# A change to a kernel

A Trainium2 kernel in raw Bass. Each change is traced through the code before it is run; then its result is given, and at the end why.

## The inputs

From the reference program:

~~~python
kernel_name = 'mk_early_fusion_d1_tok_img768_r4_32d4cd'
~~~

The reference program's inputs, by name, type and shape:

~~~text
x: float32 [8, 3, 64, 64]
txt: float32 [8, 128, 192]
L0_tok_W0: float32 [64, 48]
L0_tok_b0: float32 [64]
L0_tok_W1: float32 [64, 192]
L0_tok_b1: float32 [64]
L0_tok_W2: float32 [64, 768]
L0_tok_b2: float32 [64]
L0_tok_Wf: float32 [192, 192]
L0_tok_bf: float32 [192]
L0_tok_idx0: int32 [4096]
L0_tok_idx1: int32 [1024]
L0_tok_idx2: int32 [256]
L0_attn_w_qkv: float32 [12, 3, 192, 64]
L0_attn_w_o: float32 [768, 192]
L0_ffn_Wr: float32 [8, 192]
L0_ffn_Wi: float32 [8, 768, 192]
L0_ffn_bi: float32 [8, 768]
L0_ffn_Wo: float32 [8, 192, 768]
L0_ffn_bo: float32 [8, 192]
~~~

## The kernel

This version passes the check below. Parts that the changes do not touch are left out, as marked.

~~~python
from contextlib import ExitStack
import numpy as np
import concourse.bass as bass
from concourse import mybir
F32 = mybir.dt.float32
F32R = mybir.dt.float32r
I32 = mybir.dt.int32
U32 = mybir.dt.uint32
ALU = mybir.AluOpType
ACT = mybir.ActivationFunctionType
AX_X = mybir.AxisListType.X
# ... lines 12 to 17 stand in the diff
D = 192
KH = D // 2
MT = SEQ // P
NT = B * MT
NTOK = NT * P
HEADS, DH = 12, 64
NPAIR = HEADS // 2
DI = HEADS * DH
EMB = 64
E = 8
# ... lines 28 to 30 left out
REGION = NTOK + P
NBLK = 2 * NT + E
NBLK_LOADED = NBLK + 4
SPARE = NBLK_LOADED - 2 * NT
SLOTS = E * REGION + SPARE * P
ROW = D + 2
EPS = 1e-5
PRIMED = 1
class FillCount:
    def __init__(self, engine, free=None):
        self.engine, self.free = engine, free
        self.n, self.step_start, self.before, self.batch_first = [0, 0], [0, 0], None, None
    def enter_loop(self):
        self.before, self.n = self.n, [0, 0]
    def leave_loop(self):
        self.n = [self.before[j] + (B - 1) * self.n[j] for j in range(2)]
        self.before = None
    def count(self, j, b, n, per_batch):
        return n if self.before is None else (b - 1) * per_batch[j] + self.before[j] + n
    def done(self, j, b):
        return self.count(j, b, self.n[j], self.per_batch)
    def next(self, j, b):
        self.engine.wait_ge(self.free[j], self.done(j, b) + PRIMED)
        self.n[j] += 1
        return j
    def settled(self, b):
        for j in range(2):
            self.engine.wait_ge(self.free[j], self.done(j, b) + PRIMED)
    def settled_before_step(self, b):
        for j in range(2):
            self.engine.wait_ge(self.free[j], self.count(j, b, self.step_start[j], self.per_batch) + PRIMED)
    per_batch = (14, 13)
# ... lines 63 to 70 stand in the diff
    def sem(name):
        return ctx.enter_context(nc.semaphore(name))
    with ctx:
        h = sb(ctx, "h", [P, NT + MT, D])
        wi = sb(ctx, "wi", [KH + 1, 2, E * F])
        ident = sb(ctx, "ident", [P, P])
        tri = sb(ctx, "tri", [P, P])
        ones = sb(ctx, "ones", [P, P])
        wr = sb(ctx, "wr", [KH, 2, E])
        epsc = sb(ctx, "epsc", [P, 1])
        stats = sb(ctx, "stats", [P, NT + MT, 6])
        mv = sb(ctx, "mv", [P, NT + MT, 2])
        rstd = sb(ctx, "rstd", [P, NT + MT])
# ... lines 84 to 106 stand in the diff
        ya = sb(tk, "ya", [P, B * TOK_IMG])
# ... lines 108 to 128 stand in the diff
        pT = sb(at, "pT", [P, MT, SEQ])
# ... lines 130 to 162 stand in the diff
        bo_bc = sb(mo, "bo_bc", [P, E * D])
        xr = [sb(mo, f"xr{u}", [P, ROW]) for u in range(2)]
        dst = [sb(mo, f"dst{u}", [P, 2]) for u in range(2)]
        dst_next = [sb(mo, f"dst_next{u}", [P, 2]) for u in range(2)]
        xT = [sb(mo, f"xT{u}", [KH + 1, 2, P]) for u in range(2)]
        hs = sb(mo, "hs", [P, F])
        hT = sb(mo, "hT", [P, FT, P])
# ... lines 170 to 181 stand in the diff
        a_xn = sem("batch_normalised")
        x_full = [sem("projection0_ready"), sem("projection1_ready")]
        x_hi = [sem("projection0_high_part_ready"), sem("projection1_high_part_ready")]
        w_split, w_high = sem("attention_weights_split"), sem("attention_weights_high_parts")
        x_free = [sem("projection0_copied"), sem("projection1_copied")]
        s_full, s_max, exp_done = sem("scores_ready"), sem("max_ready"), [sem(f"exp_done{m}") for m in range(MT)]
        r_ready, p_ready, p_free = sem("sum_inverted"), sem("probs_ready"), [sem("probs0_used"), sem("probs1_used")]
        t_full, t_free = sem("probs_transposed"), [sem("transpose0_copied"), sem("transpose1_copied")]
        o_full, o_free = sem("head_pair_ready"), sem("head_pair_copied")
        h_done = sem("attention_added")
        r_ln, r_copy, r_gap, r_exp, r_masks, r_slot, r_free, r_end, r_blk = map(sem, (
            "router_input_ready", "routed_rows_copied", "logit_gap_ready", "gap_exp_ready", "choice_masks_ready",
            "slots_ready", "routed_rows_free", "pad_slots_ready", "block_experts_ready"))
        r_chain = sem("router_dve_step")
        s_scat, s_pads = sem("rows_scattered"), sem("padding_scattered")
        s_rconst, s_rpad = sem("router_constants_loaded"), sem("padding_rows_loaded")
        b_load = [sem("block_loaded0"), sem("block_loaded1")]
        b_x, b_xev, b_h, b_g, b_t, b_tev, b_y, b_yev, b_yw = map(sem, (
            "block_transposed", "block_transpose_copied", "hidden_ready", "gelu_done", "hidden_transposed",
            "hidden_transpose_copied", "expert_out_ready", "expert_bias_added", "expert_out_weighted"))
        b_addr, b_dst = sem("next_addresses_copied"), sem("addresses_ready")
        y_free = [sem("result0_free"), sem("result1_free")]
        b_scat = [sem("result_scattered0"), sem("result_scattered1")]
        z_load = [sem("results_loaded0"), sem("results_loaded1")]
        z_chain, z_sum, z_out = sem("first_result_added"), sem("output_tile_ready"), sem("output_stored")
        primed = [*x_free, *exp_done, *p_free, *t_free, o_free, r_free, b_xev, b_tev, b_yev, *y_free]
        block = ctx.enter_context(nc.Block())
        h_flat = h[:].rearrange("p t d -> p (t d)")
        def staged(kt, part):
            if kt == 0:
                return oT[0:KH, 2 * part:2 * part + 2, :].rearrange("p a b -> p (a b)")
# ... lines 213 to 223 stand in the diff
                sp.dma_start(dst_[:], src).then_inc(s_tokw, 16)
            sp.dma_start(wfa[:], WfT[0:P, :]).then_inc(s_tokw, 16)
            sp.dma_start(wfb[:], WfT[P:D, :]).then_inc(s_tokw, 16)
            sp.dma_start(bca[0:EMB, :], b0).then_inc(s_tokw, 16)
# ... lines 228 to 250 stand in the diff
            def first_slot(n):
                return sp.value_load(brow[0:1, bass.ds(n, 1)], min_val=0, max_val=SLOTS - P)
            for u in range(2):
                sp.dma_start(xr[u][:], xg[bass.ds(first_slot(u), P), :]).then_inc(b_load[u], 16)
            with sp.Fori(0, NBLK // 2) as i:
                for u in range(2):
# ... lines 257 to 259 left out
                    sp.dma_start(xr[u][:], xg[bass.ds(slot, P), :]).then_inc(b_load[u], 16)
# ... lines 261 to 264 left out
            for b in range(B):
# ... lines 266 to 268 left out
                for c in range(2):
                    src = z[c * NTOK + b * SEQ:c * NTOK + (b + 1) * SEQ, :].rearrange("(m p) d -> p m d", p=P)
                    sp.dma_start(zc[c][b % 2][:], src).then_inc(z_load[b % 2], 16)
# ... lines 272 to 277 left out
        @block.gpsimd
        def _(pool):
            for s in primed:
                pool.sem_inc(s, PRIMED)
# ... lines 282 to 299 stand in the diff
                    pool.memset(kz[i][0][s][DH:P, :].bitcast(F32), 0.0).then_inc(s_setup, 1)
                    pool.memset(kz[i][1][s][0:DH, :].bitcast(F32), 0.0).then_inc(s_setup, 1)
            def scatter_rows(r):
                pool.wait_ge(r_copy, r + 1)
                pool.wait_ge(r_slot, r + 1)
                pool.nop(nofuse=True)
                for c in range(2):
                    for m in range(MT):
                        pool.indirect_dma_start(out=xg, out_offset=bass.IndirectOffsetOnAxis(ap=sloti[:, c, m:m + 1], axis=0),
                                                in_=rows[c][:, m, :], in_offset=None).then_inc(s_scat, 16)
                pool.wait_ge(s_scat, 16 * 2 * MT * (r + 1) if isinstance(r, int) else r * (16 * 2 * MT) + 16 * 2 * MT)
                pool.sem_inc(r_free, 1)
# ... lines 312 to 322 stand in the diff
            with pool.Fori(0, NBLK // 2) as i:
                for u in range(2):
                    pool.wait_ge(b_yw, 2 * i + u + 1)
                    pool.nop(nofuse=True)
                    pool.indirect_dma_start(out=z, out_offset=bass.IndirectOffsetOnAxis(ap=dst[u][:, 0:1].bitcast(I32), axis=0),
                                            in_=yv[u][:], in_offset=None).then_inc(b_scat[u], 16)
                    pool.wait_ge(b_scat[u], 16 * (i + 1))
                    pool.sem_inc(y_free[u], 1)
# ... lines 331 to 383 stand in the diff
                last.then_inc(t_pe, 1)
                k += 1
            for b in range(0, B, 2):
                start_product(k)
                for j in range(2):
                    last = pe.matmul(bank[k % 4][0:EMB, j * TOK_IMG:(j + 1) * TOK_IMG],
# ... lines 390 to 399 stand in the diff
                    k += 1
            PB = [bank[0], bank[1]]
# ... lines 402 to 408 stand in the diff
            fills = FillCount(pe, x_free)
            def split_product(o, lhsT, rhs, kts):
                steps_ = [(kt, a, c) for kt in range(kts) for a, c in PARTS]
                for i, (kt, a, c) in enumerate(steps_):
                    last = pe.matmul(o, lhsT(kt, a), rhs(kt, c), start=i == 0, stop=i == len(steps_) - 1)
                return last
            def transpose_tokens(b, nth):
                pe.wait_ge(a_xn, nth + 1)
                for kt in range(2):
                    o = PB[fills.next(kt, b)]
                    for m in range(MT):
                        last = pe.transpose(o[0:KH, m * P:(m + 1) * P], xnb[:, m, kt * KH:(kt + 1) * KH], ident[:])
                    last.then_inc(x_full[kt], 1)
            def values(b, m, j):
                o = PB[fills.next(j, b)]
                c0 = 2 * DI + j * 384
                split_product(o[:, 0:384], lambda kt, a: xb[a][:, kt, m * P:(m + 1) * P],
                              lambda kt, c: wq[c][:, kt, c0:c0 + 384], 2).then_inc(x_full[j], 1)
# ... lines 427 to 455 left out
            def route_rank(b, r):
# ... lines 457 to 459 left out
                pe.matmul(o[:, E * MT:2 * E * MT], ones[:], msum[:], start=True, stop=True).then_inc(x_full[1], 1)
# ... lines 461 to 494 left out
            def batch(b, route):
                for n in range(HEADS):
# ... lines 497 to 506 left out
                    if n % 2 == 0:
                        pe.wait_ge(o_free, b * NPAIR + p + PRIMED)
# ... lines 509 to 522 left out
                pe.wait_ge(o_free, b * NPAIR + NPAIR + PRIMED)
# ... lines 524 to 555 left out
            pe.wait_ge(s_moew, 64)
            pe.wait_ge(s_setup, 13)
# ... lines 558 to 561 left out
            with pe.Fori(0, NBLK // 2) as i:
                ex = [expert_of_block(2 * i + u) for u in range(3)]
                for u in range(2):
                    n = 2 * i + u
                    for f in range(2):
                        pe.wait_ge(b_g, 2 * n + f + 1)
                        pe.wait_ge(b_tev, 2 * n + PRIMED)
                        for j in range(3):
                            last = pe.transpose(TT[f][:, j * P:(j + 1) * P], hs[:, (3 * f + j) * P:(3 * f + j + 1) * P], ident[:])
# ... lines 571 to 574 left out
                    for j in range(FT):
                        if j % 3 == 0:
                            pe.wait_ge(b_tev, 2 * n + j // 3 + 1 + PRIMED)
                        last = pe.matmul(YB[u][:, 0:D], hT[:, j, :], wo2[:, bass.ds(ex[u] * FT + j, 1), :].rearrange("p o d -> p (o d)"),
# ... lines 579 to 581 left out
        def _(act):
            def tok_copy(k, out_, in_, bias=None):
                act.wait_ge(t_pe, k + 1)
                act.wait_ge(t_ev, k)
                if bias is None:
# ... lines 587 to 624 stand in the diff
                seen.n[j] += 1
            def tokens(b):
                for kt in range(2):
                    full(kt, b)
                    act.activation(xb[0][:, kt, :], bank[kt][0:KH, 0:SEQ], ACT.Copy).then_inc(x_hi[kt], 1)
            def values(b, m, j):
                if j == 0:
                    full(0, b)
                    act.activation(v[:, m, 0:384], bank[0][:, 0:384], ACT.Copy).then_inc(x_free[0], 1)
                else:
                    seen.n[1] += 1
            def projected(b, p, j):
                full(j, b)
                if j == 0:
                    act.activation(qT[p % 2][0][:], bank[0][:, 0:SEQ], ACT.Copy, scale=DH ** -0.5).then_inc(x_hi[0], 1)
                else:
                    act.activation(kz[p % 2][0][0][0:DH, :], bank[1][0:DH, 0:SEQ], ACT.Copy)
                    act.activation(kz[p % 2][1][0][DH:P, :], bank[1][DH:P, 0:SEQ], ACT.Copy).then_inc(x_hi[1], 1)
            def logits_copied(b):
                full(0, b)
                act.activation(logits[:].rearrange("p t e -> p (t e)"), bank[0][:, 0:MT * E], ACT.Copy).then_inc(x_free[0], 1)
            def ranks_copied(b):
                full(1, b)
                act.activation(rank[:].rearrange("p a n -> p (a n)"), bank[1][:, 0:2 * E * MT], ACT.Copy).then_inc(x_free[1], 1)
            def route_transposed(b, kt):
                full(kt, b)
                act.activation(xt[:, kt, :], bank[kt][0:KH, 0:SEQ], ACT.Copy).then_inc(x_free[kt], 1)
# ... lines 652 to 685 left out
            def copy_rows(r):
                act.wait_ge(r_ln, r + 1)
                act.activation(rows[1][:, :, 0:D], rows[0][:, :, 0:D], ACT.Copy).then_inc(r_copy, 1)
            def gap_exp(r):
                act.wait_ge(r_gap, r + 1)
                act.activation(wts[:, 1, :], wts[:, 0, :], ACT.Exp).then_inc(r_exp, 1)
            def batch(b, route):
                for n in range(HEADS):
                    act.wait_ge(p_free[(n + 1) % 2], b * (HEADS // 2) + (n + 1) // 2 + PRIMED)
                    for j in range(2):
                        e = n * MT + j
                        act.wait_ge(t_full, b * HEADS * MT + e + 1)
                        act.activation(pT[:, j, :], bank[5 + e % 2][:, 0:SEQ], ACT.Copy).then_inc(t_free[e % 2], 1)
# ... lines 699 to 725 left out
            with act.Fori(0, NBLK // 2) as i:
                for u in range(2):
                    for f in range(2):
                        act.wait_ge(b_h, 4 * i + 2 * u + f + 3)
# ... lines 730 to 769 stand in the diff
                dve.wait_ge(x_hi[j], highs.done(j, b) + 1)
                highs.n[j] += 1
                seen.n[j] += 1
            def full(j, b):
                dve.wait_ge(x_full[j], seen.done(j, b) + 1)
                seen.n[j] += 1
            def normalised(nth):
                for m in range(MT):
                    t = nth * MT + m
                    last = dve.tensor_scalar(xnb[:, m, :], h_flat[:, bass.ds(t * D, D)], mv[:, bass.ds(t, 1), 0:1].rearrange("p o d -> p (o d)"),
                                             rstd[:, bass.ds(t, 1)], ALU.subtract, ALU.mult)
                last.then_inc(a_xn, 1)
            def tokens(b):
                for kt in range(2):
                    high(kt, b)
                    dve.tensor_tensor(xb[1][:, kt, :], bank[kt][0:KH, 0:SEQ], xb[0][:, kt, :].bitcast(F32), ALU.subtract).then_inc(x_free[kt], 1)
# ... lines 786 to 802 left out
            def step(instruction, r, last=False):
                steps[0] += 1
                instruction.then_inc(r_chain, 1)
                dve.wait_ge(r_chain, r * STEPS + steps[0])
            v_, y, q = (rs[:, i, :] for i in range(3))
            def route_norm(b, r):
                steps[0] = 0
                for j in range(2):
                    dve.wait_ge(x_free[j], seen.done(j, b) + PRIMED)
# ... lines 812 to 837 left out
            def route_choose(b, r):
                seen.n[0] += 1
                dve.wait_ge(x_free[0], seen.done(0, b) + PRIMED)
# ... lines 841 to 848 left out
            def route_masks(r):
                dve.tensor_tensor(wts[:, 0, :], mx8[:, :, 1], mx8[:, :, 0], ALU.subtract).then_inc(r_gap, 1)
# ... lines 851 to 856 left out
                dve.tensor_tensor(msum[:], m01[:, 0].rearrange("p e t -> p (e t)"), m01[:, 1].rearrange("p e t -> p (e t)"), ALU.add).then_inc(r_masks, 1)
# ... lines 858 to 865 left out
            def route_slots(b, r):
                seen.n[1] += 1
                dve.wait_ge(x_free[1], seen.done(1, b) + PRIMED)
# ... lines 869 to 881 left out
                dve.tensor_copy(sloti[:], slotf[:]).then_inc(r_slot, 1)
# ... lines 883 to 915 left out
            def row_max(b, n, m):
                dve.wait_ge(s_full, b * HEADS * MT + n * MT + m + 1)
                dve.tensor_reduce(nmax[:, n % 2, m:m + 1], bank[2 + m][:, 0:SEQ], AX_X, ALU.max, negate=True).then_inc(s_max, 1)
            def pair_copied(b, p):
                dve.wait_ge(o_full, b * NPAIR + p + 1)
                dve.tensor_copy(oT[:, p, :], bank[7][:, 0:SEQ]).then_inc(o_free, 1)
            def normalise(b, n):
                for m in range(MT):
                    dve.wait_ge(exp_done[m], b * HEADS + n + 1 + PRIMED)
                dve.reciprocal(rinv[:, n % 2, :], rsum[:, n % 2, :]).then_inc(r_ready, 1)
# ... lines 926 to 935 left out
            projected(0, 0, 1)
            projected(0, 1, 0)
            projected(0, 1, 1)
# ... lines 939 to 945 stand in the diff
                    for m in range(MT):
                        row_max(b, n + 1, m)
                    if n % 2 == 0 and n > 0:
# ... lines 949 to 955 left out
                    dve.tensor_copy(pT[:, 2, :], bank[5 + e % 2][:, 0:SEQ]).then_inc(t_free[e % 2], 1)
# ... lines 957 to 959 left out
                pair_copied(b, NPAIR - 1)
# ... lines 961 to 965 left out
                for m in range(MT):
                    full(m % 2, b)
                    t = b * MT + m
                    dst_ = h_flat[:, bass.ds(t * D, D)]
                    dve.tensor_tensor(dst_, dst_, bank[m % 2][:, 0:D], ALU.add).then_inc(x_free[m % 2], 1)
# ... lines 971 to 983 left out
            dve.engine_nop().then_inc(h_done, B * MT)
# ... lines 985 to 988 left out
            route_rows(r)
            seen.n = [seen.n[j] + 1 for j in range(2)]
            route_choose(B, r)
# ... lines 992 to 1000 stand in the diff
            step(dve.tensor_copy(nbf[:], nbi[:]), r)
            step(dve.tensor_tensor_scan(binc[:], ones[:, 0:E], nbf[:], 0.0, ALU.mult, ALU.add), r)
            step(dve.tensor_tensor(bcmp[:], binc[0:1, :].rearrange("p (o e) -> p o e", o=1).broadcast_to([1, NBLK_LOADED, E]), bn[:], ALU.is_le), r)
            step(dve.tensor_reduce(bexf[:], bcmp[:], AX_X, ALU.add), r)
            step(dve.tensor_scalar(bexf[:], bexf[:], float(E - 1), None, ALU.min), r)
            step(dve.tensor_copy(bex[:], bexf[:]), r)
            step(dve.tensor_scalar(nbf[:], nbf[:], -float(P), float(REGION), ALU.mult, ALU.add), r)
            step(dve.tensor_tensor(bcmp[:], bcmp[:], nbf[0:1, :].rearrange("p (o e) -> p o e", o=1).broadcast_to([1, NBLK_LOADED, E]), ALU.mult), r)
            step(dve.tensor_reduce(bexf[:], bcmp[:], AX_X, ALU.add), r)
            step(dve.tensor_scalar(bn[:, :, 0], bn[:, :, 0], float(P), None, ALU.mult), r)
            step(dve.tensor_tensor(bexf[:], bexf[:], bn[:, :, 0], ALU.add), r)
            step(dve.tensor_copy(brow[:], bexf[:]), r)
            dve.engine_nop().then_inc(r_blk, 1)
            def block_copy(u, it):
                dve.wait_ge(b_x, 2 * it + u + 1)
                dve.tensor_copy(xT[u][0:KH, :, :], bank[6][0:KH, 0:2 * P].rearrange("p (k n) -> p k n", k=2)).then_inc(b_xev, 1)
            def address_copy(u, it):
                dve.wait_ge(b_load[u], 16 * (it + 1))
                dve.tensor_copy(dst_next[u][:].bitcast(I32), xr[u][:, D:ROW].bitcast(I32)).then_inc(b_addr, 1)
            dve.wait_ge(s_moew, 64)
# ... lines 1021 to 1023 left out
            with dve.Fori(0, NBLK // 2) as i:
                ex = [dve.value_load(bex[0:1, bass.ds(2 * i + u, 1)], min_val=0, max_val=E - 1) for u in range(2)]
                for u in range(2):
# ... lines 1027 to 1032 left out
                    dve.tensor_copy(dst[u][:].bitcast(I32), dst_next[u][:].bitcast(I32)).then_inc(b_dst, 1)
                    dve.wait_ge(b_y, 2 * i + u + 1)
                    dve.tensor_tensor(yv[u][:], bank[4 + u][:, 0:D], bo_bc[:, bass.ds(ex[u] * D, D)], ALU.add).then_inc(b_yev, 1)
# ... lines 1036 to 1039 left out
            for b in range(B):
                dve.wait_ge(z_load[b % 2], 32 * (b // 2 + 1))
                hb = h[:, b * MT:(b + 1) * MT, :]
                dve.tensor_tensor(hb, hb, zc[0][b % 2][:], ALU.add).then_inc(z_chain, 1)
                dve.wait_ge(z_chain, b + 1)
                dve.tensor_tensor(hb, hb, zc[1][b % 2][:], ALU.add).then_inc(z_sum, 1)
def interpolation(n_in, n_out):
    pos = (np.arange(n_out, dtype=np.float32) + np.float32(0.5)) * np.float32(n_in / n_out) - np.float32(0.5)
    pos = np.clip(pos, 0.0, n_in - 1).astype(np.float32)
    lo = np.floor(pos).astype(np.int64)
    hi = np.minimum(lo + 1, n_in - 1)
    w = (pos - lo).astype(np.float32)
    m = np.zeros((n_in, n_out), np.float32)
    m[lo, np.arange(n_out)] += np.float32(1.0) - w
    m[hi, np.arange(n_out)] += w
    return m
def shape_constants():
    a1 = interpolation(64, TOK_IMG)
    a2 = interpolation(16, TOK_IMG)
    big = np.zeros((P, B, TOK_IMG), np.float32)
    for b in range(B):
        big[16 * b:16 * b + 16, b] = a2
    p = np.arange(P)
    dest = np.stack([c * NTOK + np.arange(NT)[None, :] * P + p[:, None] for c in range(2)], 1).astype(np.int32)
    pads = np.zeros((P, E, ROW), np.float32)
    pads[:, :, D] = (2 * NTOK + np.arange(E)[None, :] * P + p[:, None]).astype(np.int32).view(np.float32)
# ... lines 1066 to 1072 stand in the diff
        "expert_of": np.broadcast_to(np.arange(E, dtype=np.float32)[None, :, None], (P, E, MT)).copy(),
        "keep": np.broadcast_to((np.arange(E * MT) % MT != 0).astype(np.float32), (P, E * MT)).copy(),
# ... lines 1075 to 1081 stand in the diff
def kernel(x, txt, L0_tok_W0, L0_tok_b0, L0_tok_W1, L0_tok_b1, L0_tok_W2, L0_tok_b2, L0_tok_Wf, L0_tok_bf,
           L0_tok_idx0, L0_tok_idx1, L0_tok_idx2, L0_attn_w_qkv, L0_attn_w_o, L0_ffn_Wr, L0_ffn_Wi, L0_ffn_bi,
           L0_ffn_Wo, L0_ffn_bo):
    import concourse.bacc as bacc
    from concourse.bass_utils import run_bass_kernel_spmd
    x = np.asarray(x)
    def patches(p):
        n = IMG // p
        return x.reshape(B, CH, n, p, n, p).transpose(2, 4, 0, 3, 5, 1)
    def halves(w):
        return w.reshape(2, KH, -1).transpose(1, 0, 2)
    a = np.asarray
# ... lines 1094 to 1100 stand in the diff
        "W2T": a(L0_tok_W2).T.reshape(8, 96, EMB).transpose(1, 0, 2), "b2": a(L0_tok_b2).reshape(-1, 1),
        "WfT": a(L0_tok_Wf).T, "bf": a(L0_tok_bf).reshape(1, -1),
        "idx0": a(L0_tok_idx0), "idx1": a(L0_tok_idx1), "idx2": a(L0_tok_idx2),
        "wqkv": halves(a(L0_attn_w_qkv).transpose(2, 1, 0, 3).reshape(D, 3 * DI)),
        "wo": a(L0_attn_w_o).reshape(NPAIR, P, D).transpose(1, 0, 2),
        "WrT": halves(a(L0_ffn_Wr).T),
        "WiT": halves(a(L0_ffn_Wi).transpose(2, 0, 1).reshape(D, E * F)),
        "bi": a(L0_ffn_bi).reshape(1, -1),
        "WoT": a(L0_ffn_Wo).transpose(0, 2, 1).reshape(E * FT, P, D).transpose(1, 0, 2),
        "bo": a(L0_ffn_bo).reshape(1, -1),
# ... lines 1111 to 1114 left out
    for name, value in arrays.items():
        value = np.ascontiguousarray(value)
        given["in_" + name] = value
        aps[name] = nc.dram_tensor("in_" + name, value.shape, mybir.dt.from_np(value.dtype), kind="ExternalInput").ap()
    aps["xg"] = nc.dram_tensor("routed_rows", (SLOTS, ROW), F32, kind="Internal").ap()
    aps["z"] = nc.dram_tensor("routed_results", (2 * NTOK + (E + SPARE) * P, D), F32, kind="Internal").ap()
    aps["out"] = nc.dram_tensor("out_0", (B, SEQ, D), F32, kind="ExternalOutput").ap()
# ... lines 1122 to 1124 left out
~~~

## The check

Each version is built for the chip and then run in the instruction-level simulator with its race detector on. The run must end, and the outputs must be finite and agree with the reference within bounds. A version can fail by a data race, a semaphore race, a deadlock, NaN or inf, wrong values, a read of memory that it has not written, or a refusal by the build. The simulator fills memory that was never written with NaN and refuses most reads of bytes that still belong to an earlier tile. The race detector takes semaphore waits and drains, with what follows from them, as order. Queue order serves between TensorE's matmuls and transposes, except in the row-tile case below; on another engine it does not order a compute instruction's write after an earlier compute instruction's read, whatever the distance. It also counts as data races, when nothing orders them, two engines on one PSUM bank and 32-partition quadrant, reads included; two matmuls from different row tiles of one tiling mode into one bank and quadrant; and two Pool instructions in which different Q7 cores both read or both write the same 16 partitions, the cores being counted from each operand's start partition. A wait on an engine's compute instruction covers its earlier compute instructions. Most reads of SBUF or PSUM bytes last written under another tensor's name are refused, padding included.

## Change 1, to the kernel above

~~~diff
--- before.py
+++ after.py
@@ -12,6 +12,7 @@
 P = 128
 B = 8
 IMG, CH, GP = 64, 3, 16
+G1, G2 = 8, 2
 TOK_IMG = IMG * IMG // GP
 TOK_TXT = 128
 SEQ = TOK_IMG + TOK_TXT
@@ -63,8 +64,8 @@
 class SplitCount(FillCount):
     per_batch = (7, 7)
 def fused_layer_kernel(nc, xp0, xp1, xp2, txt, W0T, b0, W1T, b1, W2T, b2, WfT, bf, idx0, idx1, idx2,
-                       wqkv, wo, WrT, WiT, bi, WoT, bo, base2, ident_c, tri_c, A1, A2, expert_of, keep,
-                       region_c, place_c, block_no, dest_c, pad_rows, spare_rows, xg, z, out):
+                       wqkv, wo, WrT, WiT, bi, WoT, bo, ident_c, tri_c, A1, A2, expert_of, keep,
+                       region_c, block_no, dest_c, pad_rows, spare_rows, xg, z, out):
     ctx = ExitStack()
     def sb(stack, name, shape, dt=F32):
         return stack.enter_context(nc.sbuf_tensor(name, shape, dt))
@@ -84,23 +85,22 @@
         dest = sb(ctx, "dest", [P, 2, NT], I32)
         eo = sb(ctx, "eo", [P, E, MT])
         kp = sb(ctx, "kp", [P, E * MT])
-        place = sb(ctx, "place", [P, 1])
         nxt = sb(ctx, "nxt", [P, E])
         bn = sb(ctx, "bn", [1, NBLK_LOADED, E])
         bex = sb(ctx, "bex", [1, NBLK_LOADED], I32)
         brow = sb(ctx, "brow", [1, NBLK_LOADED], I32)
         tk = ExitStack()
         i0 = sb(tk, "i0", [P, 2, GP], I32)
-        i1 = sb(tk, "i1", [64, GP], I32)
-        i2 = sb(tk, "i2", [P, GP], I32)
-        i2b = sb(tk, "i2b", [P, GP], I32)
+        i1 = sb(tk, "i1", [P, G1], I32)
+        i2 = sb(tk, "i2", [P, G2], I32)
         g0 = sb(tk, "g0", [P, 2, GP, B * 3])
-        g1 = sb(tk, "g1", [64, GP, B * 12])
-        g2 = sb(tk, "g2", [P, GP, 48])
+        g1 = sb(tk, "g1", [P, G1, B * 12])
+        g2 = sb(tk, "g2", [P, G2, B * 48])
         g0b = sb(tk, "g0b", [P, 2, B, GP * 3])
-        g1b = sb(tk, "g1b", [64, B, GP * 12])
-        g0t = sb(tk, "g0t", [48, B * TOK_IMG])
-        g1t = sb(tk, "g1t", [96, 2, 512])
+        g1b = sb(tk, "g1b", [P, B, G1 * 12])
+        g2b = sb(tk, "g2b", [P, B, G2 * 48])
+        g0t = sb(tk, "g0t", [48, B * P])
+        g1t = sb(tk, "g1t", [96, B, P])
         g2t = sb(tk, "g2t", [96, 8, P])
         e1 = sb(tk, "e1", [64, 512])
         e2 = sb(tk, "e2", [P, EMB])
@@ -108,21 +108,36 @@
         yb = sb(tk, "yb", [EMB, B * TOK_IMG])
         a1 = sb(tk, "a1", [64, TOK_IMG])
         a2 = sb(tk, "a2", [P, B, TOK_IMG])
-        w0 = sb(tk, "w0", [48, EMB])
-        w1 = sb(tk, "w1", [96, 2, EMB])
-        w2 = sb(tk, "w2", [96, 8, EMB])
-        wfa = sb(tk, "wfa", [P, D])
-        wfb = sb(tk, "wfb", [EMB, D])
-        bca = sb(tk, "bca", [P, 1])
-        bcb = sb(tk, "bcb", [EMB, 1])
-        bf_bc = sb(tk, "bf_bc", [P, D])
         tk.close()
+        ro = ExitStack()
+        rows = [sb(ro, f"rows{c}", [P, MT, ROW]) for c in range(2)]
+        xt = sb(ro, "xt", [KH, 2, SEQ])
+        mv2 = sb(ro, "mv2", [P, MT, 2])
+        rs = sb(ro, "rs", [P, 3, MT])
+        rsi = sb(ro, "rsi", [P, MT], I32)
+        logits = sb(ro, "logits", [P, MT, E])
+        mx8 = sb(ro, "mx8", [P, MT, 8])
+        ix8 = sb(ro, "ix8", [P, MT, 8], U32)
+        ixf = sb(ro, "ixf", [P, 2, MT])
+        m01 = sb(ro, "m01", [P, 2, E, MT])
+        msum = sb(ro, "msum", [P, E * MT])
+        rank = sb(ro, "rank", [P, 2, E * MT])
+        inc = sb(ro, "inc", [P, E * MT])
+        slotf = sb(ro, "slotf", [P, 2, MT])
+        sloti = sb(ro, "sloti", [P, 2, MT], I32)
+        wts = sb(ro, "wts", [P, 2, MT])
+        tmp = sb(ro, "tmp", [P, 2, E * MT])
+        base = sb(ro, "base", [P, E])
+        nbi = sb(ro, "nbi", [P, E], I32)
+        nbf = sb(ro, "nbf", [P, E])
+        binc = sb(ro, "binc", [P, E])
+        ends = sb(ro, "ends", [1, E], I32)
+        pads = sb(ro, "pads", [P, E, ROW])
+        bcmp = sb(ro, "bcmp", [1, NBLK_LOADED, E])
+        bexf = sb(ro, "bexf", [1, NBLK_LOADED])
         at = ExitStack()
-        wq = [sb(at, f"wq{s}", [KH, 2, 3 * DI], F32R) for s in range(2)]
-        wot = sb(at, "wot", [P, NPAIR, D])
         xnb = sb(at, "xnb", [P, MT, D])
         xb = [sb(at, f"xb{s}", [KH, 2, SEQ], F32R) for s in range(2)]
-        v = sb(at, "v", [P, MT, DI])
         qT = [[sb(at, f"qT{i}{s}", [P, SEQ], F32R) for s in range(2)] for i in range(2)]
         kz = [[[sb(at, f"kz{i}{j}{s}", [P, SEQ], F32R) for s in range(2)] for j in range(2)] for i in range(2)]
         pr = [sb(at, f"pr{i}", [P, MT, SEQ]) for i in range(2)]
@@ -130,33 +145,18 @@
         nmax = sb(at, "nmax", [P, 2, MT])
         rsum = sb(at, "rsum", [P, 2, MT])
         rinv = sb(at, "rinv", [P, 2, MT])
+        wot = sb(at, "wot", [P, NPAIR, D])
+        wq = [sb(at, f"wq{s}", [KH, 2, 3 * DI], F32R) for s in range(2)]
+        v = sb(at, "v", [P, MT, DI])
         oT = sb(at, "oT", [P, NPAIR, SEQ])
-        rows = [sb(at, f"rows{c}", [P, MT, ROW]) for c in range(2)]
-        xt = sb(at, "xt", [KH, 2, SEQ])
-        mv2 = sb(at, "mv2", [P, MT, 2])
-        rs = sb(at, "rs", [P, 3, MT])
-        rsi = sb(at, "rsi", [P, MT], I32)
-        logits = sb(at, "logits", [P, MT, E])
-        mx8 = sb(at, "mx8", [P, MT, 8])
-        ix8 = sb(at, "ix8", [P, MT, 8], U32)
-        ixf = sb(at, "ixf", [P, 2, MT])
-        m01 = sb(at, "m01", [P, 2, E, MT])
-        msum = sb(at, "msum", [P, E * MT])
-        rank = sb(at, "rank", [P, 2, E * MT])
-        inc = sb(at, "inc", [P, E * MT])
-        slotf = sb(at, "slotf", [P, 2, MT])
-        sloti = sb(at, "sloti", [P, 2, MT], I32)
-        wts = sb(at, "wts", [P, 2, MT])
-        tmp = sb(at, "tmp", [P, 2, E * MT])
-        base = sb(at, "base", [P, E])
-        nbi = sb(at, "nbi", [P, E], I32)
-        nbf = sb(at, "nbf", [P, E])
-        binc = sb(at, "binc", [P, E])
-        padf = sb(at, "padf", [P, E])
-        padi = sb(at, "padi", [P, E], I32)
-        pads = sb(at, "pads", [P, E, ROW])
-        bcmp = sb(at, "bcmp", [1, NBLK_LOADED, E])
-        bexf = sb(at, "bexf", [1, NBLK_LOADED])
+        w0 = sb(at, "w0", [48, EMB])
+        w1 = sb(at, "w1", [96, 2, EMB])
+        w2 = sb(at, "w2", [96, 8, EMB])
+        wfa = sb(at, "wfa", [P, D])
+        wfb = sb(at, "wfb", [EMB, D])
+        bca = sb(at, "bca", [P, 1])
+        bcb = sb(at, "bcb", [EMB, 1])
+        bf_bc = sb(at, "bf_bc", [P, D])
         at.close()
         mo = ExitStack()
         wo2 = sb(mo, "wo2", [P, E * FT, D])
@@ -170,12 +170,16 @@
         yv = [sb(mo, f"yv{u}", [P, D]) for u in range(2)]
         zc = [[sb(mo, f"z{c}{u}", [P, MT, D]) for u in range(2)] for c in range(2)]
         mo.close()
+        ro.close()
         bank = [ctx.enter_context(nc.psum_tensor(f"bank{i}", [P, 512], F32)) for i in range(8)]
-        s_idx, s_const, s_g, s_i2, s_tokw, s_txt, s_moew = map(sem, (
-            "indices_loaded", "constants_loaded", "patches_gathered", "level2_index_ready",
+        s_idx, s_const, s_tokw, s_txt, s_moew = map(sem, (
+            "indices_loaded", "constants_loaded",
             "tokenizer_weights_loaded", "text_loaded", "expert_weights_loaded"))
         s_attw, s_xginit = sem("attention_weights_loaded"), sem("slots_initialised")
         s_setup = sem("constants_set")
+        s_g1, s_g2 = sem("patches1_gathered"), sem("patches2_gathered")
+        s_g0 = [sem("patches0_gathered0"), sem("patches0_gathered1")]
+        s_wot = sem("output_weights_loaded")
         t_grp = sem("patches_regrouped")
         t_pe, t_ev, t_h = sem("tokenizer_product_ready"), sem("tokenizer_product_copied"), sem("image_tokens_ready")
         ln_chain, ln_var, ln_std, ln_rstd = sem("ln_dve_step"), sem("variances_ready"), sem("std_ready"), sem("rstd_ready")
@@ -213,11 +217,11 @@
             return v[0:KH, part, :]
         @block.sync
         def _(sp):
+            for a in range(GP // G1):
+                sp.dma_start(i1[64 * a:64 * a + 64, :], idx1.rearrange("(t a j) -> a t j", j=G1, t=64)[a]).then_inc(s_idx, 16)
+            for a in range(GP // G2):
+                sp.dma_start(i2[16 * a:16 * a + 16, :], idx2.rearrange("(t a j) -> a t j", j=G2, t=16)[a]).then_inc(s_idx, 16)
             sp.dma_start(i0[:], idx0.rearrange("(a t i) -> t a i", a=2, i=GP)).then_inc(s_idx, 16)
-            sp.dma_start(i1[:], idx1.rearrange("(t i) -> t i", i=GP)).then_inc(s_idx, 16)
-            for b in range(B):
-                sp.dma_start(i2[16 * b:16 * b + 16, :], idx2.rearrange("(t i) -> t i", i=GP)).then_inc(s_idx, 16)
-            sp.dma_start(i2b[:], base2).then_inc(s_idx, 16)
             for dst_, src in ((ident, ident_c), (tri, tri_c), (wr, WrT)):
                 sp.dma_start(dst_[:], src).then_inc(s_const, 16)
             for dst_, src in ((w0, W0T), (w1, W1T), (w2, W2T), (a1, A1), (a2, A2)):
@@ -228,23 +232,28 @@
             sp.dma_start(bca[EMB:P, :], b1).then_inc(s_tokw, 16)
             sp.dma_start(bcb[:], b2).then_inc(s_tokw, 16)
             sp.dma_start(bf_bc[:], bf.broadcast_to([P, D])).then_inc(s_tokw, 16)
+            for kt in range(2):
+                for part in range(3):
+                    sp.dma_start(staged(kt, part), wqkv[:, kt, part * DI:(part + 1) * DI]).then_inc(s_attw, 16)
             for b in range(B):
                 sp.dma_start(h[:, b * MT + 2, :], txt[b]).then_inc(s_txt, 16)
             sp.dma_start(wi[0:KH, :, :], WiT).then_inc(s_moew, 16)
             sp.dma_start(wi[KH:KH + 1, 1, :], bi).then_inc(s_moew, 16)
-            for dst_, src in ((eo, expert_of), (kp, keep), (nxt, region_c), (place, place_c), (bn, block_no), (dest, dest_c)):
+            for dst_, src in ((eo, expert_of), (kp, keep), (nxt, region_c), (bn, block_no), (dest, dest_c)):
                 sp.dma_start(dst_[:], src).then_inc(s_rconst, 16)
             sp.dma_start(xg[E * REGION:SLOTS, :], spare_rows).then_inc(s_xginit, 16)
             sp.wait_ge(t_h, 16)
-            for kt in range(2):
-                for part in range(3):
-                    sp.dma_start(staged(kt, part), wqkv[:, kt, part * DI:(part + 1) * DI]).then_inc(s_attw, 16)
-            sp.dma_start(wot[:], wo).then_inc(s_attw, 16)
+            sp.dma_start(wot[:], wo).then_inc(s_wot, 16)
             sp.dma_start(pads[:], pad_rows).then_inc(s_rpad, 16)
             sp.wait_ge(h_done, B * MT)
             sp.dma_start(wo2[:], WoT).then_inc(s_moew, 16)
             sp.dma_start(bo_bc[:], bo.broadcast_to([P, E * D])).then_inc(s_moew, 16)
             sp.wait_ge(s_xginit, 16)
+            sp.wait_ge(s_rpad, 16)
+            sp.wait_ge(r_end, 1)
+            for e in range(E):
+                end = sp.value_load(ends[0:1, e:e + 1], min_val=0, max_val=SLOTS - P)
+                sp.dma_start(xg[bass.ds(end, P), :], pads[:, e, :]).then_inc(s_pads, 16)
             sp.wait_ge(s_scat, 16 * 2 * NT)
             sp.wait_ge(s_pads, 16 * E)
             sp.wait_ge(r_blk, 1)
@@ -282,18 +291,17 @@
             pool.memset(ones[:], 1.0).then_inc(s_setup, 1)
             pool.memset(epsc[:], EPS).then_inc(s_setup, 1)
             pool.memset(h[:, NT:NT + MT, :], 0.0).then_inc(s_setup, 1)
-            pool.wait_ge(s_idx, 16 * (B + 3))
-            pool.tensor_tensor(i2[:], i2[:], i2b[:], ALU.add).then_inc(s_i2, 1)
-            for i in range(GP):
-                for a in range(2):
+            pool.wait_ge(s_idx, 16 * (GP // G1 + GP // G2 + 1))
+            for j in range(G1):
+                pool.indirect_dma_start(out=g1[:, j, :], out_offset=None, in_=xp1,
+                                        in_offset=bass.IndirectOffsetOnAxis(ap=i1[:, j:j + 1], axis=0)).then_inc(s_g1, 16)
+            for j in range(G2):
+                pool.indirect_dma_start(out=g2[:, j, :], out_offset=None, in_=xp2,
+                                        in_offset=bass.IndirectOffsetOnAxis(ap=i2[:, j:j + 1], axis=0)).then_inc(s_g2, 16)
+            for a in range(2):
+                for i in range(GP):
                     pool.indirect_dma_start(out=g0[:, a, i, :], out_offset=None, in_=xp0,
-                                            in_offset=bass.IndirectOffsetOnAxis(ap=i0[:, a, i:i + 1], axis=0)).then_inc(s_g, 16)
-                pool.indirect_dma_start(out=g1[:, i, :], out_offset=None, in_=xp1,
-                                        in_offset=bass.IndirectOffsetOnAxis(ap=i1[:, i:i + 1], axis=0)).then_inc(s_g, 16)
-            pool.wait_ge(s_i2, 1)
-            for i in range(GP):
-                pool.indirect_dma_start(out=g2[:, i, :], out_offset=None, in_=xp2,
-                                        in_offset=bass.IndirectOffsetOnAxis(ap=i2[:, i:i + 1], axis=0)).then_inc(s_g, 16)
+                                            in_offset=bass.IndirectOffsetOnAxis(ap=i0[:, a, i:i + 1], axis=0)).then_inc(s_g0[a], 16)
             pool.wait_ge(t_h, 16)
             for i in range(2):
                 for s in range(2):
@@ -312,11 +320,6 @@
             with pool.Fori(1, B) as b:
                 scatter_rows(b - 1)
             scatter_rows(B - 1)
-            pool.wait_ge(s_rpad, 16)
-            pool.wait_ge(r_end, 1)
-            for e in range(E):
-                pool.indirect_dma_start(out=xg, out_offset=bass.IndirectOffsetOnAxis(ap=padi[:, e:e + 1], axis=0),
-                                        in_=pads[:, e, :], in_offset=None).then_inc(s_pads, 16)
             pool.wait_ge(h_done, B * MT)
             for u in range(2):
                 pool.memset(xT[u][KH:KH + 1, 1, :], 1.0).then_inc(s_setup, 1)
@@ -331,53 +334,33 @@
         @block.tensor
         def _(pe):
             pe.wait_ge(s_const, 48)
-            pe.wait_ge(s_g, 16 * 4 * GP)
-            pe.wait_ge(t_grp, 3)
             k = 0
-            def start_product(first):
-                if first >= 4:
-                    pe.wait_ge(t_ev, first - 3)
-            for b in range(0, B, 2):
-                start_product(k)
-                for j in range(4):
-                    last = pe.transpose(bank[k % 4][0:48, j * P:(j + 1) * P],
-                                        g0b[:, j % 2, b + j // 2, :], ident[:])
-                last.then_inc(t_pe, 1)
-                k += 1
-            for kt in range(2):
-                start_product(k)
-                for b in range(B):
-                    last = pe.transpose(bank[k % 4][0:96, b * 64:(b + 1) * 64],
-                                        g1b[:, b, kt * 96:(kt + 1) * 96], ident[0:64, 0:64])
-                last.then_inc(t_pe, 1)
-                k += 1
-            for kt in range(2):
-                start_product(k)
-                for j in range(4):
-                    last = pe.transpose(bank[k % 4][0:96, j * P:(j + 1) * P],
-                                        g2[:, (kt * 4 + j) * 2:(kt * 4 + j) * 2 + 2, :].rearrange("p i c -> p (i c)"), ident[:])
-                last.then_inc(t_pe, 1)
-                k += 1
+            def start_product(first, needs=0):
+                if max(first - 3, needs) > 0:
+                    pe.wait_ge(t_ev, max(first - 3, needs))
+            for level, src in ((1, g1b), (2, g2b)):
+                pe.wait_ge(t_grp, level)
+                for b in range(0, B, 4):
+                    start_product(k)
+                    for j in range(4):
+                        last = pe.transpose(bank[k % 4][0:96, j * P:(j + 1) * P], src[:, b + j, :], ident[:])
+                    last.then_inc(t_pe, 1)
+                    k += 1
             pe.wait_ge(s_tokw, 16 * 11)
-            pe.wait_ge(t_ev, 6)
+            start_product(k, 2)
             for b in range(B):
                 for kt in range(2):
-                    last = pe.matmul(bank[k % 4][0:64, b * 64:(b + 1) * 64], g1t[:, kt, b * 64:(b + 1) * 64], w1[:, kt, :],
+                    last = pe.matmul(bank[k % 4][0:64, b * 64:(b + 1) * 64], g1t[:, b, kt * 64:(kt + 1) * 64], w1[:, kt, :],
                                      start=kt == 0, stop=kt == 1)
             last.then_inc(t_pe, 1)
             k += 1
-            pe.wait_ge(t_ev, 8)
+            start_product(k, 4)
             for kt in range(8):
                 last = pe.matmul(bank[k % 4][:, 0:EMB], g2t[:, kt, :], w2[:, kt, :], start=kt == 0, stop=kt == 7)
             last.then_inc(t_pe, 1)
             k += 1
             for b in range(0, B, 2):
-                start_product(k)
-                pe.matmul(bank[k % 4][0:EMB, :], w0[:], g0t[:, b * TOK_IMG:(b + 2) * TOK_IMG],
-                          start=True, stop=True).then_inc(t_pe, 1)
-                k += 1
-            for b in range(0, B, 2):
-                start_product(k)
+                start_product(k, 5)
                 for j in range(2):
                     last = pe.matmul(bank[k % 4][EMB:P, j * TOK_IMG:(j + 1) * TOK_IMG],
                                      e1[:, (b + j) * 64:(b + j + 1) * 64], a1[:], start=True, stop=True)
@@ -390,10 +373,21 @@
                                      e2[:], a2[:, b + j, :], start=True, stop=True)
                 last.then_inc(t_pe, 1)
                 k += 1
-            pe.wait_ge(t_ev, 22)
-            for b in range(B):
-                for a in range(2):
+            for a in range(2):
+                pe.wait_ge(t_grp, 3 + a)
+                for b in range(0, B, 4):
                     start_product(k)
+                    for j in range(4):
+                        last = pe.transpose(bank[k % 4][0:48, j * P:(j + 1) * P], g0b[:, a, b + j, :], ident[:])
+                    last.then_inc(t_pe, 1)
+                    k += 1
+                for b in range(0, B, 4):
+                    start_product(k, k - 1)
+                    pe.matmul(bank[k % 4][0:EMB, :], w0[:], g0t[:, b * P:(b + 4) * P],
+                              start=True, stop=True).then_inc(t_pe, 1)
+                    k += 1
+                for b in range(B):
+                    start_product(k, k - b if b >= 4 else k - b - 1)
                     c0 = b * TOK_IMG + a * P
                     pe.matmul(bank[k % 4][:, 0:D], ya[:, c0:c0 + P], wfa[:], start=True, stop=False)
                     pe.matmul(bank[k % 4][:, 0:D], yb[:, c0:c0 + P], wfb[:], start=False, stop=True).then_inc(t_pe, 1)
@@ -402,7 +396,7 @@
             SB = bank[2:5]
             TB = bank[5:7]
             OB = bank[7]
-            pe.wait_ge(s_attw, 16 * 7)
+            pe.wait_ge(s_wot, 16)
             pe.wait_ge(w_split, 6)
             pe.wait_ge(s_setup, 11)
             PARTS = ((0, 0), (0, 1), (1, 0))
@@ -587,38 +581,42 @@
                     act.activation(out_, in_, ACT.Copy).then_inc(t_ev, 1)
                 else:
                     act.activation(out_, in_, ACT.Identity, bias=bias).then_inc(t_ev, 1)
+            for kt in range(2):
+                for part in range(3):
+                    if kt == part == 0:
+                        act.wait_ge(s_attw, 16 * 6)
+                    act.activation(wq[0][:, kt, part * DI:(part + 1) * DI], staged(kt, part), ACT.Copy).then_inc(w_high, 1)
             act.wait_ge(s_tokw, 16 * 11)
             k = 0
-            for j in range(4):
-                tok_copy(k, g0t[:, j * 512:(j + 1) * 512], bank[k % 4][0:48, :])
+            for half in range(2):
+                tok_copy(k, g1t[:, 4 * half:4 * half + 4, :].rearrange("p b t -> p (b t)"), bank[k % 4][0:96, :])
                 k += 1
-            for kt in range(2):
-                tok_copy(k, g1t[:, kt, :], bank[k % 4][0:96, :])
-                k += 1
-            for kt in range(2):
-                tok_copy(k, g2t[:, kt * 4:(kt + 1) * 4, :].rearrange("p a b -> p (a b)"), bank[k % 4][0:96, :])
+            for half in range(2):
+                tok_copy(k, g2t[:, :, 64 * half:64 * half + 64].rearrange("p a (b t) -> p b a t", t=16),
+                         bank[k % 4][0:96, :].rearrange("p (b a t) -> p b a t", a=8, t=16))
                 k += 1
             tok_copy(k, e1[:], bank[k % 4][0:64, :])
             k += 1
             tok_copy(k, e2[:], bank[k % 4][:, 0:EMB])
             k += 1
             for j in range(4):
-                tok_copy(k, ya[0:EMB, j * 512:(j + 1) * 512], bank[k % 4][0:EMB, :], bca[0:EMB, :])
-                k += 1
-            for j in range(4):
                 tok_copy(k, ya[EMB:P, j * 512:(j + 1) * 512], bank[k % 4][EMB:P, :], bca[EMB:P, :])
                 k += 1
             for j in range(4):
                 tok_copy(k, yb[:, j * 512:(j + 1) * 512], bank[k % 4][0:EMB, :], bcb[:])
                 k += 1
+            for a in range(2):
+                for half in range(2):
+                    tok_copy(k, g0t[:, half * 512:(half + 1) * 512], bank[k % 4][0:48, :])
+                    k += 1
+                for half in range(2):
+                    tok_copy(k, ya[0:EMB, :].rearrange("p (b a t) -> p b a t", a=2, t=P)[:, 4 * half:4 * half + 4, a, :],
+                             bank[k % 4][0:EMB, :].rearrange("p (b t) -> p b t", t=P), bca[0:EMB, :])
+                    k += 1
+                k += B
             act.wait_ge(s_setup, 2)
             act.wait_ge(ln_var, 1)
             act.activation(rstd[:], mv[:, :, 1], ACT.Sqrt, bias=epsc[:]).then_inc(ln_std, 1)
-            for kt in range(2):
-                for part in range(3):
-                    if kt == part == 0:
-                        act.wait_ge(s_attw, 16 * 7)
-                    act.activation(wq[0][:, kt, part * DI:(part + 1) * DI], staged(kt, part), ACT.Copy).then_inc(w_high, 1)
             seen = FillCount(act)
             def full(j, b):
                 act.wait_ge(x_full[j], seen.done(j, b) + 1)
@@ -730,40 +728,46 @@
                         act.activation(hs[:, f * FH:(f + 1) * FH], bank[f][:, 0:FH], ACT.Gelu).then_inc(b_g, 1)
         @block.vector
         def _(dve):
-            dve.wait_ge(s_g, 16 * 4 * GP)
-            for a in range(2):
-                dve.tensor_copy(g0b[:, a].rearrange("p b (i c) -> p i b c", c=3),
-                                g0[:, a].rearrange("p i (b c) -> p i b c", c=3)).then_inc(t_grp, 1)
-            dve.tensor_copy(g1b[:].rearrange("p b (i c) -> p i b c", c=12),
-                            g1[:].rearrange("p i (b c) -> p i b c", c=12)).then_inc(t_grp, 1)
-            dve.wait_ge(s_tokw, 16 * 11)
-            k = 22
-            for b in range(B):
-                for a in range(2):
-                    dve.wait_ge(t_pe, k + 1)
-                    dve.tensor_tensor(h[:, b * MT + a, :], bank[k % 4][:, 0:D], bf_bc[:], ALU.add).then_inc(t_ev, 1)
-                    k += 1
-            dve.wait_ge(t_ev, 38)
-            dve.engine_nop().then_inc(t_h, 16)
-            def layer_stats(done):
-                for t in range(NT + MT):
-                    last = dve.bn_stats(stats[:, t, :], h[:, t, :])
-                last.then_inc(ln_chain, 1)
-                dve.wait_ge(ln_chain, done)
-                for t in range(NT + MT):
-                    last = dve.bn_aggr(mv[:, t, :], stats[:, t, :])
-                last.then_inc(ln_var, 1)
-                dve.wait_ge(ln_var, done)
-            dve.wait_ge(s_txt, 16 * B)
-            layer_stats(1)
-            dve.wait_ge(ln_std, 1)
-            dve.reciprocal(rstd[:], rstd[:]).then_inc(ln_rstd, 1)
-            dve.wait_ge(ln_rstd, 1)
             for kt in range(2):
                 for part in range(3):
                     dve.wait_ge(w_high, kt * 3 + part + 1)
                     cols = slice(part * DI, (part + 1) * DI)
                     dve.tensor_tensor(wq[1][:, kt, cols], staged(kt, part), wq[0][:, kt, cols].bitcast(F32), ALU.subtract).then_inc(w_split, 1)
+            dve.wait_ge(s_g1, 16 * G1)
+            dve.tensor_copy(g1b[:].rearrange("p b (i c) -> p i b c", c=12),
+                            g1[:].rearrange("p i (b c) -> p i b c", c=12)).then_inc(t_grp, 1)
+            dve.wait_ge(s_g2, 16 * G2)
+            dve.tensor_copy(g2b[:].rearrange("p b (i c) -> p i b c", c=48),
+                            g2[:].rearrange("p i (b c) -> p i b c", c=48)).then_inc(t_grp, 1)
+            def layer_stats(tiles):
+                for t in tiles:
+                    last = dve.bn_stats(stats[:, t, :], h[:, t, :])
+                return last
+            dve.wait_ge(s_txt, 16 * B)
+            dve.wait_ge(s_setup, 3)
+            layer_stats([b * MT + 2 for b in range(B)] + list(range(NT, NT + MT)))
+            dve.wait_ge(s_tokw, 16 * 11)
+            for a in range(2):
+                dve.wait_ge(s_g0[a], 16 * GP)
+                dve.tensor_copy(g0b[:, a].rearrange("p b (i c) -> p i b c", c=3),
+                                g0[:, a].rearrange("p i (b c) -> p i b c", c=3)).then_inc(t_grp, 1)
+                k = 14 + a * 12 + 4
+                for b in range(B):
+                    dve.wait_ge(t_pe, k + 1)
+                    dve.tensor_tensor(h[:, b * MT + a, :], bank[k % 4][:, 0:D], bf_bc[:], ALU.add).then_inc(t_ev, 1)
+                    k += 1
+                dve.wait_ge(t_ev, k)
+                if a == 1:
+                    dve.engine_nop().then_inc(t_h, 16)
+                last = layer_stats([b * MT + a for b in range(B)])
+            last.then_inc(ln_chain, 1)
+            dve.wait_ge(ln_chain, 1)
+            for t in range(NT + MT):
+                last = dve.bn_aggr(mv[:, t, :], stats[:, t, :])
+            last.then_inc(ln_var, 1)
+            dve.wait_ge(ln_std, 1)
+            dve.reciprocal(rstd[:], rstd[:]).then_inc(ln_rstd, 1)
+            dve.wait_ge(ln_rstd, 1)
             seen = FillCount(dve)
             highs = SplitCount(dve)
             def high(j, b):
@@ -939,7 +943,7 @@
             for m in range(MT):
                 row_max(0, 0, m)
             normalise(0, 0)
-            dve.wait_ge(s_rconst, 16 * 6)
+            dve.wait_ge(s_rconst, 16 * 5)
             def batch(b, route):
                 for n in range(HEADS):
                     p = n // 2
@@ -992,9 +996,8 @@
             route_masks(r)
             route_weights(r)
             route_slots(B, r)
-            last = dve.tensor_scalar(padf[:], nxt[:], place[:], None, ALU.add)
-            step(last, r)
-            dve.tensor_copy(padi[:], padf[:]).then_inc(r_end, 1)
+            step(dve.tensor_copy(ends[:], nxt[0:1, :]), r)
+            dve.engine_nop().then_inc(r_end, 1)
             step(dve.tensor_scalar(base[:], eo[:, :, 0], -float(REGION), float(P - 1), ALU.mult, ALU.add), r)
             step(dve.tensor_tensor(nbi[:], nxt[:], base[:], ALU.add), r)
             step(dve.tensor_scalar(nbi[:], nbi[:], 7, None, ALU.logical_shift_right), r)
@@ -1066,7 +1069,6 @@
     spare = np.zeros((SPARE * P, ROW), np.float32)
     spare[:, D] = (2 * NTOK + E * P + np.arange(SPARE * P)).astype(np.int32).view(np.float32)
     return {
-        "base2": np.repeat((256 * (p // 16)).astype(np.int32)[:, None], GP, 1),
         "ident_c": np.eye(P, dtype=np.float32),
         "tri_c": np.triu(np.ones((P, P), np.float32), 1),
         "A1": a1, "A2": big,
@@ -1075,7 +1077,6 @@
         "block_no": np.broadcast_to(np.arange(NBLK_LOADED, dtype=np.float32)[None, :, None], (1, NBLK_LOADED, E)).copy(),
         "dest_c": dest,
         "region_c": np.broadcast_to(REGION * np.arange(E, dtype=np.float32)[None, :], (P, E)).copy(),
-        "place_c": p.astype(np.float32)[:, None],
         "pad_rows": pads,
         "spare_rows": spare,
     }
@@ -1094,7 +1095,7 @@
     arrays = {
         "xp0": patches(1).reshape(4096, B * 3),
         "xp1": patches(2).reshape(1024, B * 12),
-        "xp2": patches(4).transpose(2, 0, 1, 3, 4, 5).reshape(B * 256, 48),
+        "xp2": patches(4).reshape(256, B * 48),
         "txt": a(txt),
         "W0T": a(L0_tok_W0).T, "b0": a(L0_tok_b0).reshape(-1, 1),
         "W1T": a(L0_tok_W1).T.reshape(2, 96, EMB).transpose(1, 0, 2), "b1": a(L0_tok_b1).reshape(-1, 1),
~~~

### Trace

1. The hunks, in order.
- Constants: `G1, G2 = 8, 2`. Arguments `base2` and `place_c` go.
- SBUF: `i1`, `i2`, `g1`, `g2` regrouped, `g2b` new. Tokenizer weights move from `tk` to the end of `at`. Router buffers move to a new `ro` that starts where `tk` did. `wot`, `wq`, `v` sit later in `at`; `ends` replaces `padf`/`padi`.
- Semaphores: `s_g1`, `s_g2`, `s_g0[2]`, `s_wot` in; `s_g`, `s_i2` out.
- SP: index loads by group, `wqkv` early, `wot` on `s_wot`, pad rows as eight plain DMAs.
- Pool: 8 + 2 + 32 gathers; pad scatters gone.
- PE: products reordered, 38 in all, on `bank[k % 4]`, `t_pe`, `t_ev`.
- ACT: weight split first, copies reordered.
- DVE: split first, regroup by level, final adds in two halves, layer statistics interleaved.
- Router tail: `ends`. Host: `xp2` as (256, 384).

2. Does early `wqkv` land on live tokenizer bytes? `tk` per partition: indices 128+32+8=168; six buffers of 3072 reach about 18600; `g0t`, `g1t`, `g2t` reach about 30888; `e1`, `e2` about 33192; `ya`, `yb` about 49576; `a1`, `a2` about 58792. `ro`: `rows` 4656, `xt` 3072, small buffers 1384, `pads` 6208, `bcmp` 1920, `bexf` 240, total 17480. `at` then adds `xnb` 2304, `xb` 6144, `qT` 6144, `kz` 12288, `pr` 9216, `pT` 4608 and 72, so `wot` starts at about 58256 and `wq` at about 62864. `wq`, `v`, `oT` and the tokenizer weights lie beyond 58792. Only `wot` overlaps `a2`, and it is loaded after `sp.wait_ge(t_h, 16)`. `kz` zeroing also waits for `t_h`. Closed.

3. Does it fit? `at` ends at about 62864 + 36864 + 18432 + 5128 = 123288. The `ctx` buffers are about 75280 (`h` 20736, `wi` 49152, the rest about 5392). The sum is near 198570. The Trainium skill's SBUF page gives about 208 KiB usable, 212992. The margin is about 14 KB.

4. Does the `mo` overlay hit something live? `mo` now starts after `ro`, so `rows`, `pads` and the routing buffers survive into its life. `wo2` covers `xnb` through part of `pT`, and `bo_bc` the rest and part of `wot`. Both loads follow `sp.wait_ge(h_done, B * MT)`, which comes after the last attention add and after the PE products that consumed them. The unprinted batch lines hold the inner links; nothing printed contradicts that.

5. Index counts and layouts. `s_idx` receives 2 + 8 + 1 = 11 loads and Pool waits for `16 * (GP // G1 + GP // G2 + 1)` = 176. Partition 64a+t holds group a of token t, so `g1t[:, b, kt*64:(kt+1)*64]` is features kt*96 onward, matching `W1T.reshape(2, 96, EMB)`. For level 2, partition 16a+t and 96 features per a; the copy to `g2t[:, a, b*16+t]` agrees with `w2[:, kt, :]` and with `big`. `patches(4)` is (16,16,B,4,4,3), so (256, 384) is right. `s_attw` gets six loads and ACT waits for 96; `s_rconst` five and DVE waits for 80. `ends` is written by a waited `step` before `r_end`, and each SP pad DMA covers 128 rows from the first free slot. These close.

6. The product numbering. PE: 0-1 level 1 transposes, 2-3 level 2, 4 `e1`, 5 `e2`, 6-9 upper `ya`, 10-13 `yb`, 14-15 transposes of `g0b` a=0, 16-17 `w0` products, 18-25 final products; then 26-27, 28-29 and 30-37 for a=1. ACT takes 0-17, skips 8, takes 26-29. DVE starts at `14 + a * 12 + 4` = 18 and 30. Numbers agree. Products 4, 5 and 6 need 2, 4, 5 copies: as coded.

7. Who increments `t_ev`, and in what order? ACT's `tok_copy` has `act.wait_ge(t_pe, k + 1)` and `act.wait_ge(t_ev, k)`, so each ACT copy follows all lower increments. DVE's add has only `dve.wait_ge(t_pe, k + 1)` before its `.then_inc(t_ev, 1)`. So DVE's place in the count rests on PE. Formerly `pe.wait_ge(t_ev, 22)` put every ACT copy before the first final product; that line is removed. Does its replacement do this?

8. Product 18, a=0, b=0: `start_product(k, k - b if b >= 4 else k - b - 1)` gives max(15, 17) = 17. That admits copies 0-16, with the half-0 `ya` copy (16) done. Copy 17, half 1, may still be running: it starts on `t_pe` ≥ 18 and `t_ev` ≥ 17, the same `t_ev` value that releases product 18. Product 18 raises `t_pe` to 19 and DVE may add it and raise `t_ev`. Nothing orders DVE's increment for 18 against ACT's for 17. DVE waits for `t_ev` only after its eight adds.

9. Does any wait depend on which came first? b=1: max(16,17)=17. b=2: max(17,17)=17. b=3, product 21: max(18,17)=18. The eighteenth increment is meant to be copy 17, which reads `bank[1]`, the bank that product 21 overwrites (21 % 4 = 1). DVE's add of 18 meets the same 18. b=4, product 22: max(19,18)=19, meant to cover copy 17 because it reads `ya` half 1; adds 18 and 19 meet it without copy 17.

10. Could another order rescue this? PE's own queue orders products only. The DVE adds for 18, 19 and 20 need `bank[2]`, `bank[3]` and `bank[0]`, none tied to copy 17. ACT's copy 17 covers 512 columns while each add covers 192, so an add can plausibly finish first or close to it. When it does, PE writes `bank[1]` under ACT's read, and product 22 may read unwritten `ya`. The count is exact again at copy 26, which waits for 26. The same shape recurs at a=1: product 30 waits for 29 while copy 29 is open, and product 33 waits for 30.

11. Remaining places. `dve.wait_ge(t_ev, k)` at 26 and 38 needs every increment, so statistics and `t_h` are sound. `dve.wait_ge(s_setup, 3)` counts Pool memsets, in order, and the next increment waits for `t_h`. ACT's second `g0t` write waits for `t_pe` 27, after the first readers. No cycle of waits appears: the early split depends only on SP loads.

12. Weighing: layout, space, counts and arithmetic close. The mixed ACT and DVE increments of `t_ev` do not. The wait for 18 at product 21 can be met by either engine's increment on any schedule, whereas the `bank[1]` data race follows only when DVE is ahead. The forecast is a semaphore race on `t_ev`, with the data race as its consequence.

Verdict before the run: it fails with a semaphore race (chance of passing: 6 in 100).

### Result

The version failed with a semaphore race.

~~~text
SemaphoreRace: DVE (I-3167) increments semaphore 115:tokenizer_product_copied from 18 to 19 and is not ordered after PE (I-703)'s wait for it >= 18, which can be met by Activation (I-2541) (incremented it to 18) and also by this update: on hardware the wait may pass after either.
~~~

## Trying a fix

Steps 7 to 9 found this. PE (I-703) waits for `t_ev` >= 18 at product 21; ACT (I-2541) supplies 18 with copy 17, while DVE's add (I-3167), going from 18 to 19, follows neither. Each half's adds must start behind all lower counts.

~~~diff
--- before.py
+++ after.py
@@ -753,4 +753,5 @@
                                 g0[:, a].rearrange("p i (b c) -> p i b c", c=3)).then_inc(t_grp, 1)
                 k = 14 + a * 12 + 4
+                dve.wait_ge(t_ev, k)
                 for b in range(B):
                     dve.wait_ge(t_pe, k + 1)
~~~

The waits for 18 and 30 put DVE's first add of each half after ACT's copies 17 and 29; the other seven follow in DVE's order. Product 18 needs only 17 and copy 17 needs product 17, so no cycle of waits arises; the second half is alike with 29 and 30. No semaphore total or buffer changes. The remaining risk is a fault later in the reordered loads or the `ro` and `mo` overlays that this race hid. Chance of passing: 82 in 100.

The patched version passed the check.

The run confirms the cure; the patched version was not run on a chip. `dve.wait_ge(t_ev, k)` holds DVE's adds behind copy 17 in the first half and copy 29 in the second, so it mends the repeat at a=1 too, though no run tested either half alone. It gives up the overlap of the first add with that copy; products 18 to 20 may still run early. The printed lines show no further place.

## Why change 1 failed

The rule for a wait for at least a count decides it: where every increment adds 1, as on `t_ev`, an increment that a wait did not count is safe only when ordered after that wait, or after the increments which the wait counted. Before the change `pe.wait_ge(t_ev, 22)` stood between all ACT copies and the final products, and so before every DVE add.

A chip can be harmed: by the Trainium skill's PSUM page, a TensorE write at the same time as a ScalarE read in one bank and quadrant raises `PSUM_COLLISION`, and product 21 could so meet copy 17 on `bank[1]`. Not run.

The trace in hindsight. The forecast was right. Steps 8 and 9 decided it. The result settles that the checker objects to the count; that run had ACT first, so the `bank[1]` overwrite and the early `ya` read of steps 9 and 10 remain not run. The a=1 repeat in step 10 is real by the code, and the patched version lacks it.

Step 2 has false words: "Only `wot` overlaps `a2`". `a2` spans about bytes 50600 to 58792; `pr` (about 44360 to 53576) and `pT` (about 53576 to 58184) overlap it too, as do the 72 bytes of small buffers after `pT`. Step 4 rested on left-out batch lines.

To carry over. When one wide wait on a semaphore that two engines increment is split into per-product waits, check for each value that every increment it does not count is ordered after the wait, or after the increments that it counts.
